# A change to a kernel

A Trainium2 kernel in raw Bass. Each change is traced through the code before it is run; then its result is given, and at the end why.

## The inputs

From the reference program:

~~~python
kernel_name = 'mk_dlrm_tower_d1_rec_r8_62ba59'
~~~

The reference program's inputs, by name, type and shape:

~~~text
dense_ctx: float32 [512, 16]
ids: int32 [512, 32]
tbl_0: float32 [1250, 16]
tbl_1: float32 [125000, 16]
tbl_2: float32 [125000, 16]
tbl_3: float32 [1000, 16]
tbl_4: float32 [1000, 16]
tbl_5: float32 [12500, 16]
tbl_6: float32 [12500, 16]
tbl_7: float32 [1250, 16]
tbl_8: float32 [12500, 16]
tbl_9: float32 [12500, 16]
tbl_10: float32 [12500, 16]
tbl_11: float32 [12500, 16]
tbl_12: float32 [12500, 16]
tbl_13: float32 [125000, 16]
tbl_14: float32 [12500, 16]
tbl_15: float32 [1250, 16]
tbl_16: float32 [125000, 16]
tbl_17: float32 [12500, 16]
tbl_18: float32 [1250, 16]
tbl_19: float32 [1250, 16]
tbl_20: float32 [1000, 16]
tbl_21: float32 [125000, 16]
tbl_22: float32 [125000, 16]
tbl_23: float32 [12500, 16]
tbl_24: float32 [1000, 16]
tbl_25: float32 [1250, 16]
tbl_26: float32 [1000, 16]
tbl_27: float32 [12500, 16]
tbl_28: float32 [1250, 16]
tbl_29: float32 [1000, 16]
tbl_30: float32 [1250, 16]
tbl_31: float32 [12500, 16]
W_top1: float32 [208, 512]
b_top1: float32 [512]
W_top2: float32 [512, 256]
b_top2: float32 [256]
W_top3: float32 [256, 1]
L0_rec_W0: float32 [32, 32, 64]
L0_rec_W1: float32 [32, 64, 64]
L0_rec_W2: float32 [32, 64, 64]
~~~

## The kernel

This version passes the check below.

~~~python
from contextlib import ExitStack
import numpy as np
import concourse.bass as bass
from concourse import mybir
F32 = mybir.dt.float32
BF16 = mybir.dt.bfloat16
I32 = mybir.dt.int32
ALU = mybir.AluOpType
ACT = mybir.ActivationFunctionType
AX_X = mybir.AxisListType.X
B, M, D, H = 512, 32, 16, 64
P = 128
CH = 512
PAIR = 2 * CH
S = PAIR // D
DC = D // 2
NP = B // S
NR = NP // 2
FH = M // 2
OUT1, OUT2, NCTX = 512, 256, 16
T1 = 5
FLAT = T1 - 1
T2 = M * H // P
PARTS = 3
DMA_TILES = (3, 4, 5, 6, 7, 8, 9, 10, 11, 12, 13, 14, 15)
KEPT_TILES = tuple(t for t in range(T2) if t not in DMA_TILES)
ORDER2 = (3, 4, 6, 0, 5, 7, 9, 1, 8, 10, 12, 2, 11, 13, 14, 15)
ORDER3 = DMA_TILES + KEPT_TILES
POOL_TILES = {("L2", 0): (5, 8, 11), ("L3", 0): (5, 8, 11, 14, 0),
              ("L2", 1): (5, 8, 11), ("L3", 1): (5, 8, 11, 14, 0)}
DVE_SLOTS = 6
POOL_SLOTS = 4
BC_SLOTS = 3
GATHERS_FIRST = 11
PAD_AT, TURN_AT, HI_AT, REST_AT, MID_AT, LO_AT, KEEP_AT = 1, 3, 4, 7, 8, 9, 9
WARM_UPS = (14, 9, 12)
WARM_FROM = 6
AHEAD = (12, 13, 14)
TOWER2_AT, TOWER3_AT = (4, 7), 11
ADD_AT = 8
SUM3_AT = 4
def fill_order():
    order = []
    for j in range(2):
        order += [("bc", j, t) for t in ORDER2 if t in KEPT_TILES]
        order += [("rep", j + 1, 0)] + [("shift", j + 1, t) for t in range(FLAT)]
    return order + [("none", 2, 0)] * (-len(order) % BC_SLOTS)
FILLS = fill_order()
REAL_FILLS = [x for x in FILLS if x[0] != "none"]
FIRST_FILLS = 1 + FLAT
COPIES = [x for x in FILLS if x[0] in ("bc", "rep")]
PRODUCTS = [(layer, j, t) for j in range(2) for layer, order in (("L2", ORDER2), ("L3", ORDER3)) for t in order]
DVE_PRODUCTS = [x for x in PRODUCTS if x[2] not in POOL_TILES[x[:2]]]
POOL_PRODUCTS = [x for x in PRODUCTS if x[2] in POOL_TILES[x[:2]]]
assert len(AHEAD) == BC_SLOTS
assert len(DVE_PRODUCTS) % DVE_SLOTS == 0 and len(POOL_PRODUCTS) % POOL_SLOTS == 0
assert all(("L2", j, ORDER2[-1]) in DVE_PRODUCTS and ("L3", j, ORDER3[-1]) in DVE_PRODUCTS for j in range(2))
assert all(x in DVE_PRODUCTS for x in PRODUCTS if x[0] == "L2" and x[2] in KEPT_TILES)
def interaction_tower(nc, ids, starts, table, sel, ident, w0a, w0b, w1, w2, ctx_t,
                      wt1, bt1, wt2, bt2, wt3, x_dram, out):
    with ExitStack() as ctx:
        def sb(name, shape, dt=F32):
            return ctx.enter_context(nc.sbuf_tensor(name, shape, dt))
        def sem(name):
            return ctx.enter_context(nc.semaphore(name))
        idx = sb("idx", [P, FH], I32)
        starts_sb = sb("starts_sb", [P, FH], I32)
        rows = sb("rows", [P, FH], I32)
        emb = sb("emb", [P, 2, FH, D])
        emb_pad = sb("emb_pad", [P, DC, 2 * M])
        sel_sb = sb("sel_sb", [PARTS * M, sel.shape[1]], BF16)
        id_sb = sb("id_sb", [P, S])
        x_hi = sb("x_hi", [2 * M, CH], BF16)
        x_mid = sb("x_mid", [2 * M, CH], BF16)
        x_lo = sb("x_lo", [2 * M, CH], BF16)
        x_rest = sb("x_rest", [2 * M, CH])
        xp = sb("xp", [PARTS * M, 2, PAIR], BF16)
        x_rep = sb("x_rep", [P, PAIR])
        first_rest = sb("first_rest", [2 * M, PAIR])
        x_all = sb("x_all", [2 * M, CH])
        x_swap = sb("x_swap", [2 * M, CH])
        x_bc = sb("x_bc", [P, T2, PAIR])
        xk1 = sb("xk1", [P, PAIR])
        xk2 = sb("xk2", [P, PAIR])
        z1 = sb("z1", [P, T1, PAIR])
        z = sb("z", [P, DVE_SLOTS, PAIR])
        zp = sb("zp", [P, POOL_SLOTS, PAIR])
        relu = sb("relu", [P, 2, CH])
        sums = sb("sums", [P, 3, B])
        w0_sb = sb("w0_sb", [P, T1, H])
        w0b_sb = sb("w0b_sb", [P, FLAT, H])
        w1_sb = sb("w1_sb", [P, T2, H])
        w2_sb = sb("w2_sb", [P, T2, H])
        wt1a_sb = sb("wt1a_sb", [P, OUT1])
        wt1b_sb = sb("wt1b_sb", [H + NCTX, OUT1])
        wt1c_sb = sb("wt1c_sb", [P, OUT1])
        wt2_sb = sb("wt2_sb", [P, OUT1 // P, OUT2])
        wt3_sb = sb("wt3_sb", [P, OUT2 // P])
        bt1_sb = sb("bt1_sb", [P, OUT1 // P])
        bt2_sb = sb("bt2_sb", [P, OUT2 // P])
        h_a = sb("h_a", [P, B])
        h_b = sb("h_b", [H + NCTX, B])
        h1 = z1[:, 0:2, :].rearrange("p a (c b) -> p (a c) b", b=B)
        h2 = z1[:, 2, :].rearrange("p (c b) -> p c b", b=B)
        upper = z1[0:H, 3:5, :].rearrange("p a (c b) -> p (a c) b", b=B)[:, 0:3, :]
        y_sb = z1[0:1, 4, B:2 * B]
        assert PARTS == 3 and PAIR == 2 * CH
        acc = ctx.enter_context(nc.psum_tensor("acc", [P, 2, CH], F32))
        bc = ctx.enter_context(nc.psum_tensor("bc", [P, BC_SLOTS, PAIR], F32))
        s_idx = sem("idx_loaded")
        s_zero = sem("padding_zeroed")
        s_rows = sem("rows_numbered")
        s_padded = sem("rows_padded")
        s_go = sem("gathers_may_start")
        s_nearly = sem("all_but_last_of_first_rows_gathered")
        s_gathered = sem("rows_gathered")
        s_const = sem("x_constants_loaded")
        s_w = sem("layer_weights_loaded")
        s_wt = sem("tower_weights_loaded")
        s_w0 = sem("w0_folded")
        s_first_turned = sem("first_pair_turned")
        s_first_hi = sem("first_pair_hi_split")
        s_first_rest = sem("first_pair_rest_left")
        s_first_mid = sem("first_pair_mid_split")
        s_first_lo = sem("first_pair_lo_split")
        s_turned = sem("rows_turned")
        s_hi = sem("hi_split")
        s_rest = sem("rest_left")
        s_mid = sem("mid_split")
        s_lo = sem("lo_split")
        s_xp = [sem(f"parts_in_place_{j}") for j in range(2)]
        s_fill = sem("psum_filled")
        s_copy = sem("replica_copied")
        s_all = sem("x_all_ready")
        s_swap = sem("x_swapped")
        s_dram = sem("x_in_dram")
        s_xd = {t: sem(f"replica_{t}_loaded") for t in DMA_TILES}
        s_z1 = sem("layer1_products")
        s_z = sem("products_by_vector")
        s_zp = sem("products_by_gpsimd")
        s_used = sem("vector_products_used")
        s_zp_used = sem("gpsimd_products_used")
        s_layer1 = sem("layer1_accumulated")
        s_xk = {n: sem(f"xk{n}_ready") for n in (1, 2)}
        s_relu = {n: sem(f"relu{n}_ready") for n in (1, 2, 3)}
        s_sum = sem("dims_summed")
        s_upper = sem("upper_moved")
        s_h = sem("tower_input_ready")
        s_m1 = sem("tower1_accumulated")
        s_h1 = sem("tower1_ready")
        s_m2 = sem("tower2_accumulated")
        s_h2 = sem("tower2_ready")
        s_m3 = sem("tower3_accumulated")
        s_y = sem("y_ready")
        s_out = sem("out_written")
        block = ctx.enter_context(nc.Block())
        def filled(r, kind, j, t=0):
            return FIRST_FILLS + r * len(REAL_FILLS) + REAL_FILLS.index((kind, j, t)) + 1
        def gathered(p):
            return 16 * (WARM_FROM + FH * p)
        def relu3_read(r, j):
            return pair(r, j) + 1
        def stored(p):
            return 16 * 2 * (p + 1)
        def swapped(p):
            return 16 * 4 * (p + 1)
        def copied(r, kind, j, t=0):
            return 1 + r * len(COPIES) + COPIES.index((kind, j, t)) + 1
        def product(r, layer, j, t):
            return r * len(DVE_PRODUCTS) + DVE_PRODUCTS.index((layer, j, t)) + 1
        def pool_product(r, layer, j, t):
            return r * len(POOL_PRODUCTS) + POOL_PRODUCTS.index((layer, j, t)) + 1
        def product1(r, j, t):
            return T1 * (2 * r + j) + t + 1
        def parts(r):
            return 16 * 2 * PARTS * (r + 1)
        def used(r, layer, j, t):
            return DVE_SLOTS + product(r, layer, j, t)
        def pair(r, j):
            return 2 * r + j + 1
        tower_parts = (slice(0, B - S), slice(B - S, B))
        first_three = bc[0:PARTS * M, FILLS.index(("shift", 2, 1)) % BC_SLOTS, :]
        def chunk(c):
            return slice(c * CH, (c + 1) * CH)
        def tower1_psum(n):
            return bc[:, n // 2, (n % 2) * B:(n % 2 + 1) * B]
        def fill_slot(kind, j, t=0):
            return FILLS.index((kind, j, t)) % BC_SLOTS
        def product_slot(layer, j, t):
            return DVE_PRODUCTS.index((layer, j, t)) % DVE_SLOTS
        def pool_slot(layer, j, t):
            return POOL_PRODUCTS.index((layer, j, t)) % POOL_SLOTS
        def wait_replica(eng, r, layer, j, t):
            if t in DMA_TILES:
                eng.wait_ge(s_xd[t], 16 * 2 * pair(r, j))
            else:
                eng.wait_ge(s_copy, copied(r, "bc", j, t))
        @block.sync
        def _(sp):
            def load_indices(p):
                for g in range(2):
                    sp.dma_start(idx[g * S:(g + 1) * S, :],
                                 ids.rearrange("(p s) (g f) -> p g s f", s=S, g=2)[p, g]).then_inc(s_idx, 16)
            def place_part(n, j):
                for c in range(2):
                    sp.dma_start(xp[n * M:(n + 1) * M, j, chunk(c)],
                                 (x_hi, x_mid, x_lo)[n][c * M:(c + 1) * M, :]).then_inc(s_xp[j], 16)
            load_indices(0)
            sp.dma_start(starts_sb[:], starts).then_inc(s_idx, 16)
            sp.dma_start(sel_sb[:], sel).then_inc(s_const, 16)
            for g in range(2):
                sp.dma_start(id_sb[g * S:(g + 1) * S, :], ident).then_inc(s_const, 16)
            sp.dma_start(w0_sb[:], w0a).then_inc(s_w, 16)
            sp.dma_start(w0b_sb[:], w0b).then_inc(s_w, 16)
            sp.dma_start(w1_sb[:], w1.rearrange("m h k -> (m h) k").rearrange("(t p) k -> p t k", p=P)
                         ).then_inc(s_w, 16)
            sp.dma_start(w2_sb[:], w2.rearrange("m h k -> (m h) k").rearrange("(t p) k -> p t k", p=P)
                         ).then_inc(s_w, 16)
            sp.dma_start(wt1a_sb[:], wt1[0:P, :]).then_inc(s_wt, 16)
            sp.dma_start(wt1b_sb[:], wt1[P:P + H + NCTX, :]).then_inc(s_wt, 16)
            for q in range(2):
                sp.dma_start(wt1c_sb[q * H:(q + 1) * H, :], wt1[P:P + H, :]).then_inc(s_wt, 16)
            sp.dma_start(wt2_sb[:], wt2.rearrange("(t p) n -> p t n", p=P)).then_inc(s_wt, 16)
            sp.dma_start(wt3_sb[:], wt3).then_inc(s_wt, 16)
            sp.dma_start(bt1_sb[:], bt1).then_inc(s_wt, 16)
            sp.dma_start(bt2_sb[:], bt2).then_inc(s_wt, 16)
            sp.dma_start(h_b[H:H + NCTX, :], ctx_t).then_inc(s_wt, 16)
            def store_x(p):
                sp.wait_ge(s_all, p + 1)
                for c in range(2):
                    sp.dma_start(x_dram[p, :, chunk(c)], x_all[c * M:(c + 1) * M, :]).then_inc(s_dram, 16)
            def swap_halves():
                for q in range(0, 2 * M, M):
                    for to, of in ((q, q + M // 2), (q + M // 2, q)):
                        sp.dma_start(x_swap[to:to + M // 2, :], x_all[of:of + M // 2, :]).then_inc(s_swap, 16)
            def load_replicas(p, t):
                for q in range(2):
                    row = x_dram[p, 2 * t + q:2 * t + q + 1, :]
                    sp.dma_start(x_bc[q * H:(q + 1) * H, t, :], row.to_broadcast([H, PAIR])
                                 ).then_inc(s_xd[t], 16)
            sp.wait_ge(s_rows, 1)
            load_indices(1)
            store_x(0)
            swap_halves()
            sp.wait_ge(s_dram, stored(0))
            for t in DMA_TILES:
                load_replicas(0, t)
            def pass_(r, j, load, more):
                p = 2 * r + j
                if load:
                    sp.wait_ge(s_rows, p + 2)
                    load_indices(p + 2)
                if not more:
                    return
                for n, s_part in enumerate((s_hi, s_mid, s_lo)):
                    sp.wait_ge(s_part, p + 1)
                    place_part(n, 1 - j)
                store_x(p + 1)
                sp.wait_ge(s_dram, stored(p + 1))
                swap_halves()
                for t in DMA_TILES:
                    if ("L3", j, t) in DVE_PRODUCTS:
                        sp.wait_ge(s_z, product(r, "L3", j, t))
                    else:
                        sp.wait_ge(s_zp, pool_product(r, "L3", j, t))
                    load_replicas(p + 1, t)
            with sp.Fori(0, NR - 1) as r:
                for j in range(2):
                    pass_(r, j, True, True)
            pass_(NR - 1, 0, False, True)
            sp.wait_ge(s_y, 2)
            sp.dma_start(out.rearrange("b n -> n b"), y_sb).then_inc(s_out, 16)
            sp.wait_ge(s_out, 16)
        @block.gpsimd
        def _(pool):
            def number_rows(p):
                pool.wait_ge(s_idx, 16 * (2 * p + 3))
                nc.gpsimd.tensor_tensor(rows[:], idx[:], starts_sb[:], ALU.add).then_inc(s_rows, 1)
            def gather(j, first, last, s_done=s_gathered):
                for f in range(first, last):
                    nc.gpsimd.indirect_dma_start(
                        emb[:, j, f, :], None, table,
                        bass.IndirectOffsetOnAxis(rows[:, f:f + 1], axis=0)).then_inc(s_done, 16)
            def multiply(r, layer, j):
                xk, s_ready = (xk1, s_xk[1]) if layer == "L2" else (xk2, s_xk[2])
                pool.wait_ge(s_ready, 4 * pair(r, j))
                for which, _, t in [x for x in POOL_PRODUCTS if x[:2] == (layer, j)]:
                    wait_replica(pool, r, layer, j, t)
                    pool.wait_ge(s_zp_used, pool_product(r, layer, j, t))
                    nc.gpsimd.tensor_tensor(zp[:, pool_slot(layer, j, t), :], x_bc[:, t, :], xk[:],
                                            ALU.mult).then_inc(s_zp, 1)
            def pass_(r, j, more):
                multiply(r, "L2", j)
                if more:
                    p = 2 * r + j + 2
                    pool.wait_ge(s_gathered, gathered(p - 1))
                    number_rows(p)
                    pool.wait_ge(s_padded, 2 * (p - 1))
                    pool.wait_ge(s_rows, p + 1)
                    nc.gpsimd.sem_inc(s_go, 1)
                    gather(j, 0, GATHERS_FIRST)
                multiply(r, "L3", j)
                if more:
                    gather(j, GATHERS_FIRST, FH)
            number_rows(0)
            pool.wait_ge(s_rows, 1)
            gather(0, 0, FH - WARM_FROM, s_nearly)
            gather(0, FH - WARM_FROM, FH)
            pool.wait_ge(s_gathered, gathered(0))
            pool.wait_ge(s_nearly, 16 * (FH - WARM_FROM))
            number_rows(1)
            pool.wait_ge(s_rows, 2)
            gather(1, 0, FH)
            with pool.Fori(0, NR - 1) as r:
                for j in range(2):
                    pass_(r, j, True)
            for j in range(2):
                pass_(NR - 1, j, False)
        @block.scalar
        def _(act):
            def copy_bc(r, j, t):
                act.wait_ge(s_z, product(r, "L2", j, t))
                nc.scalar.activation(x_bc[:, t, :], bc[:, fill_slot("bc", j, t), :], ACT.Copy).then_inc(s_copy, 1)
            def copy_rep(r, j):
                act.wait_ge(s_fill, filled(r, "rep", j))
                nc.scalar.activation(x_rep[:], bc[:, fill_slot("rep", j), :], ACT.Copy).then_inc(s_copy, 1)
            def pad(j):
                padded = emb_pad[:].rearrange("p d (c g f) -> p g d c f", c=2, g=2)
                for g in range(2):
                    nc.scalar.activation(padded[g * S:(g + 1) * S, g, :, :, :],
                                         emb[g * S:(g + 1) * S, j, :, :].rearrange("p f (c d) -> p d c f", c=2),
                                         ACT.Copy).then_inc(s_padded, 1)
            def split_hi(n, at):
                act.wait_ge(s_turned, n)
                nc.scalar.activation(x_hi[:], acc[0:2 * M, at, :], ACT.Copy).then_inc(s_hi, 1)
            def keep_x(at):
                nc.scalar.activation(x_all[:], acc[0:2 * M, at, :], ACT.Copy).then_inc(s_all, 1)
            def split_mid(n):
                act.wait_ge(s_rest, n)
                nc.scalar.activation(x_mid[:], x_rest[:], ACT.Copy).then_inc(s_mid, 1)
            def evacuate(layer, at):
                if layer < 3:
                    xk = (xk1, xk2)[layer - 1]
                    for c in range(2):
                        for half in range(2):
                            nc.scalar.activation(xk[half * H:(half + 1) * H, c * CH:(c + 1) * CH],
                                                 acc[c * H:(c + 1) * H, at, :], ACT.Relu).then_inc(s_xk[layer], 1)
                nc.scalar.activation(relu[:, at, :], acc[:, at, :], ACT.Relu).then_inc(s_relu[layer], 1)
            def move_upper(part):
                act.wait_ge(s_sum, 3 * NP - 2 + part)
                cols, layers = tower_parts[part], slice(0, 3 - part)
                nc.scalar.activation(upper[:, layers, cols], sums[H:P, layers, cols], ACT.Copy).then_inc(s_upper, 1)
            def tower1(part):
                cols = tower_parts[part]
                for n in range(OUT1 // P):
                    act.wait_ge(s_m1, (OUT1 // P) * part + n + 1)
                    nc.scalar.activation(h1[:, n, cols], tower1_psum(n)[:, cols], ACT.Relu,
                                         bias=bt1_sb[:, n:n + 1]).then_inc(s_h1, 1)
            def tower2_and_3(part):
                cols = tower_parts[part]
                for n in range(OUT2 // P):
                    act.wait_ge(s_m2, (OUT2 // P) * part + n + 1)
                    nc.scalar.activation(h2[:, n, cols], bc[:, 2, n * B:(n + 1) * B][:, cols], ACT.Relu,
                                         bias=bt2_sb[:, n:n + 1]).then_inc(s_h2, 1)
                act.wait_ge(s_m3, part + 1)
                nc.scalar.activation(y_sb[:, cols], acc[0:1, 0, cols], ACT.Copy).then_inc(s_y, 1)
            def pass_(r, j, more, last=False):
                for n, t in enumerate(ORDER2):
                    if t in KEPT_TILES:
                        copy_bc(r, j, t)
                    if last and n == 7:
                        move_upper(0)
                    if more and n == PAD_AT:
                        act.wait_ge(s_gathered, gathered(2 * r + j + 1))
                        pad(1 - j)
                    if more and n == HI_AT:
                        split_hi(pair(r, j), 1 - j)
                    if more and n == MID_AT:
                        split_mid(pair(r, j))
                    if more and n == KEEP_AT:
                        act.wait_ge(s_rest, pair(r, j))
                        act.wait_ge(s_dram, stored(2 * r + j))
                        act.wait_ge(s_swap, swapped(2 * r + j))
                        keep_x(1 - j)
                if more:
                    copy_rep(r, j + 1)
                act.wait_ge(s_used, used(r, "L2", j, ORDER2[-1]))
                evacuate(2, j)
                if more:
                    act.wait_ge(s_layer1, 2 * pair(r, j + 1))
                    evacuate(1, 1 - j)
                if last:
                    act.wait_ge(s_wt, 16 * 9)
                    tower1(0)
                    move_upper(1)
                    tower2_and_3(0)
                act.wait_ge(s_used, used(r, "L3", j, ORDER3[-1]))
                evacuate(3, j)
            nc.scalar.sem_inc(s_relu[3], 1)
            act.wait_ge(s_zero, 1)
            act.wait_ge(s_nearly, 16 * (FH - WARM_FROM))
            act.wait_ge(s_gathered, gathered(0))
            pad(0)
            for c in range(2):
                act.wait_ge(s_first_turned, c + 1)
                nc.scalar.activation(xp[0:PARTS * M, 0, chunk(c)], first_three[:, chunk(c)], ACT.Copy
                                     ).then_inc(s_first_hi, 1)
            for c in range(2):
                act.wait_ge(s_first_rest, c + 1)
                nc.scalar.activation(xp[0:2 * M, 0, chunk(c)], first_rest[:, chunk(c)], ACT.Copy
                                     ).then_inc(s_first_mid, 1)
            for c in range(2):
                kept = nc.scalar.activation(x_all[c * M:(c + 1) * M, :], first_three[0:M, chunk(c)], ACT.Copy)
            kept.then_inc(s_all, 1)
            copy_rep(-1, 2)
            act.wait_ge(s_layer1, 2)
            evacuate(1, 0)
            with act.Fori(0, NR - 1) as r:
                for j in range(2):
                    pass_(r, j, True)
            pass_(NR - 1, 0, True)
            pass_(NR - 1, 1, False, True)
            tower1(1)
            tower2_and_3(1)
        @block.vector
        def _(dve):
            def subtract_hi(n, at):
                dve.wait_ge(s_hi, n)
                nc.vector.tensor_tensor(x_rest[:], acc[0:2 * M, at, :], x_hi[:], ALU.subtract).then_inc(s_rest, 1)
            def split_lo(n):
                dve.wait_ge(s_mid, n)
                nc.vector.tensor_tensor(x_lo[:], x_rest[:], x_mid[:], ALU.subtract).then_inc(s_lo, 1)
            def sum_dims(layer, n, j, p):
                dve.wait_ge(s_relu[layer], n)
                nc.vector.tensor_reduce(sums[:, layer - 1, bass.ts(p, S)],
                                        relu[:, j, :].rearrange("p (d b) -> p b d", b=S),
                                        AX_X, ALU.add).then_inc(s_sum, 1)
            def multiply1(r, j):
                dve.wait_ge(s_copy, copied(r, "rep", j))
                for t in range(FLAT):
                    dve.wait_ge(s_fill, filled(r, "shift", j, t))
                    nc.vector.tensor_tensor(z1[:, t, :], bc[:, fill_slot("shift", j, t), :], x_rep[:],
                                            ALU.mult).then_inc(s_z1, 1)
                dve.wait_ge(s_all, 2 * r + j + 1)
                dve.wait_ge(s_swap, swapped(2 * r + j))
                nc.vector.tensor_tensor(z1[0:2 * M, FLAT, 0:CH], x_all[:], x_swap[:], ALU.mult).then_inc(s_z1, 1)
            def multiply(r, layer, j, t):
                dve.wait_ge(s_used, product(r, layer, j, t))
                out_z = z[:, product_slot(layer, j, t), :]
                if layer == "L2" and t in KEPT_TILES:
                    dve.wait_ge(s_fill, filled(r, "bc", j, t))
                    x = bc[:, fill_slot("bc", j, t), :]
                else:
                    wait_replica(dve, r, layer, j, t)
                    x = x_bc[:, t, :]
                nc.vector.tensor_tensor(out_z, x, (xk1 if layer == "L2" else xk2)[:], ALU.mult).then_inc(s_z, 1)
            def add_chunks(part):
                dve.wait_ge(s_upper, part + 1)
                dve.wait_ge(s_sum, 3 * NP - 2 + part)
                cols = tower_parts[part]
                for n, dst in list(enumerate((h_a[0:H, cols], h_a[H:P, cols], h_b[0:H, cols])))[:3 - part]:
                    nc.vector.tensor_tensor(dst, sums[0:H, n, cols], upper[:, n, cols], ALU.add).then_inc(s_h, 1)
            def layer2(r, j, steps, turn=False):
                if 0 in steps:
                    dve.wait_ge(s_xk[1], 4 * pair(r, j))
                for n in steps:
                    if ("L2", j, ORDER2[n]) in DVE_PRODUCTS:
                        multiply(r, "L2", j, ORDER2[n])
                    if turn and n == REST_AT:
                        subtract_hi(pair(r, j), 1 - j)
                    if turn and n == LO_AT:
                        split_lo(pair(r, j))
            def layers1_and_3(r, j, more):
                if more:
                    multiply1(r, j + 1)
                dve.wait_ge(s_xk[2], 4 * pair(r, j))
                for n, t in enumerate(ORDER3):
                    if ("L3", j, t) in DVE_PRODUCTS:
                        multiply(r, "L3", j, t)
                    if n == 1:
                        sum_dims(2, pair(r, j), j, 2 * r + j)
                    if more and n == 4:
                        sum_dims(1, pair(r, j + 1), 1 - j, 2 * r + j + 1)
                    if not more and n == ADD_AT:
                        add_chunks(1)
            def round_(r, more):
                layer2(r, 0, range(SUM3_AT + 1, T2), True)
                layers1_and_3(r, 0, True)
                layer2(r, 1, range(SUM3_AT + 1))
                sum_dims(3, relu3_read(r, 0), 0, 2 * r)
                layer2(r, 1, range(SUM3_AT + 1, T2), more)
                if not more:
                    add_chunks(0)
                layers1_and_3(r, 1, more)
                if more:
                    layer2(r + 1, 0, range(SUM3_AT + 1))
                sum_dims(3, relu3_read(r, 1), 1, 2 * r + 1)
            nc.vector.memset(emb_pad[:], 0.0).then_inc(s_zero, 1)
            dve.wait_ge(s_w, 16 * 4)
            for q, rows, t in ((M, M, 0), (2 * M, 2 * M, 0), (0, M, 1)):
                w, wb = w0_sb[q:q + rows, t:FLAT, :], w0b_sb[q:q + rows, t:, :]
                nc.vector.tensor_tensor(w, w, wb, ALU.add).then_inc(s_w0, 1)
            for c in range(2):
                dve.wait_ge(s_first_hi, c + 1)
                nc.vector.tensor_tensor(first_rest[:, chunk(c)], first_three[0:2 * M, chunk(c)],
                                        xp[0:2 * M, 0, chunk(c)], ALU.subtract).then_inc(s_first_rest, 1)
            for c in range(2):
                dve.wait_ge(s_first_mid, c + 1)
                nc.vector.tensor_tensor(xp[0:M, 0, chunk(c)], first_rest[0:M, chunk(c)],
                                        xp[0:M, 0, chunk(c)], ALU.subtract).then_inc(s_first_lo, 1)
            multiply1(-1, 2)
            layer2(0, 0, range(SUM3_AT + 1))
            sum_dims(1, 1, 0, 0)
            with dve.Fori(0, NR - 1) as r:
                round_(r, True)
            round_(NR - 1, False)
        @block.tensor
        def _(pe):
            def keep_warm(times, unused):
                for _ in range(times):
                    nc.tensor.matmul(unused, sel_sb[:, 0:P], sel_sb[:, 0:CH], start=True, stop=True)
            def turn_first_pair():
                pe.wait_ge(s_padded, 2)
                for c in range(2):
                    for dd, part in np.ndindex(DC, PARTS):
                        q = c * DC + dd
                        mm = nc.tensor.matmul(first_three[part * M:(part + 1) * M, q * S:(q + 1) * S],
                                              emb_pad[:, dd, c * M:(c + 1) * M], id_sb[:], start=True, stop=True)
                    mm.then_inc(s_first_turned, 1)
            def turn(p, at):
                pe.wait_ge(s_padded, 2 * (p + 1))
                for dd in range(DC):
                    mm = nc.tensor.matmul(acc[0:2 * M, at, dd * S:(dd + 1) * S], emb_pad[:, dd, :],
                                          id_sb[:], start=True, stop=True)
                mm.then_inc(s_turned, 1)
            def replicate(slot, kind, j, t):
                n = {"rep": 0, "shift": 1 + t, "bc": 1 + FLAT + t}[kind]
                for c in range(2):
                    mm = nc.tensor.matmul(bc[:, slot, c * CH:(c + 1) * CH], sel_sb[:, n * P:(n + 1) * P],
                                          xp[:, j % 2, c * CH:(c + 1) * CH], start=True, stop=True)
                mm.then_inc(s_fill, 1)
            def fill(r, n):
                if FILLS[n % len(FILLS)][0] == "none":
                    return
                before = n - BC_SLOTS
                if FILLS[before][0] == "none":
                    before -= BC_SLOTS
                kind, j, t = FILLS[before]
                if kind in ("bc", "rep"):
                    pe.wait_ge(s_copy, copied(r, kind, j, t))
                if kind == "shift":
                    pe.wait_ge(s_z1, product1(r, j, t))
                kind, j, t = FILLS[n % len(FILLS)]
                if kind == "rep":
                    pe.wait_ge(s_xp[j % 2], parts(r))
                replicate(n % BC_SLOTS, kind, j, t)
            def fill_after(r, kind, j, t, more):
                n = FILLS.index((kind, j, t)) + BC_SLOTS
                if more or n < FILLS.index(("rep", 2, 0)):
                    fill(r, n)
            def accumulate(zt, w, at, first, last):
                for c in range(2):
                    mm = nc.tensor.matmul(acc[c * H:(c + 1) * H, at, :], w, zt[:, chunk(c)],
                                          start=first, stop=last)
                return mm
            def accumulate_flat(j):
                for c in range(2):
                    rows = slice(c * M, (c + 1) * M)
                    nc.tensor.matmul(acc[c * H:(c + 1) * H, j % 2, :], w0_sb[rows, FLAT, :],
                                     z1[rows, FLAT, 0:CH], start=False, stop=True).then_inc(s_layer1, 1)
            def layer23(r, layer, j, t, n):
                w = (w1_sb if layer == "L2" else w2_sb)[:, t, :]
                if (layer, j, t) in DVE_PRODUCTS:
                    pe.wait_ge(s_z, product(r, layer, j, t))
                    zt, s_done = z[:, product_slot(layer, j, t), :], s_used
                else:
                    pe.wait_ge(s_zp, pool_product(r, layer, j, t))
                    zt, s_done = zp[:, pool_slot(layer, j, t), :], s_zp_used
                accumulate(zt, w, j, n == 0, n == T2 - 1).then_inc(s_done, 1)
            def layer1(r, j, more):
                fill_after(r, "rep", j, 0, more)
                for t in range(FLAT):
                    pe.wait_ge(s_z1, product1(r, j, t))
                    accumulate(z1[:, t, :], w0_sb[:, t, :], j % 2, t == 0, False)
                    fill_after(r, "shift", j, t, more)
                pe.wait_ge(s_z1, product1(r, j, FLAT))
                accumulate_flat(j)
                if j == 2:
                    for n, (kind, _, _) in enumerate(FILLS):
                        if kind == "none":
                            fill(r, n + BC_SLOTS)
            def tower1(part):
                cols = tower_parts[part]
                below = slice(H if part else 0, H + NCTX)
                pe.wait_ge(s_h, 3 + 2 * part)
                for n in range(OUT1 // P):
                    dst = tower1_psum(n)[:, cols]
                    nc.tensor.matmul(dst, wt1a_sb[:, n * P:(n + 1) * P], h_a[:, cols], start=True, stop=False)
                    mm = nc.tensor.matmul(dst, wt1b_sb[below, n * P:(n + 1) * P], h_b[below, cols], start=False,
                                          stop=(part == 0))
                    if part == 0:
                        mm.then_inc(s_m1, 1)
            def tower1_last_pair():
                cols = tower_parts[1]
                pe.wait_ge(s_sum, 3 * NP)
                for n in range(OUT1 // P):
                    nc.tensor.matmul(tower1_psum(n)[:, cols], wt1c_sb[:, n * P:(n + 1) * P], sums[:, 2, cols],
                                     start=False, stop=True).then_inc(s_m1, 1)
            def tower2(part, n):
                cols = tower_parts[part]
                for c in range(OUT1 // P):
                    pe.wait_ge(s_h1, (OUT1 // P) * part + c + 1)
                    mm = nc.tensor.matmul(bc[:, 2, n * B:(n + 1) * B][:, cols], wt2_sb[:, c, n * P:(n + 1) * P],
                                          h1[:, c, cols], start=(c == 0), stop=(c == OUT1 // P - 1))
                mm.then_inc(s_m2, 1)
            def tower3(part):
                cols = tower_parts[part]
                for c in range(OUT2 // P):
                    pe.wait_ge(s_h2, (OUT2 // P) * part + c + 1)
                    mm = nc.tensor.matmul(acc[0:1, 0, cols], wt3_sb[:, c:c + 1], h2[:, c, cols],
                                          start=(c == 0), stop=(c == OUT2 // P - 1))
                mm.then_inc(s_m3, 1)
            def pass_(r, j, more, last=False):
                pe.wait_ge(s_relu[1], pair(r, j))
                for n, t in enumerate(ORDER2):
                    layer23(r, "L2", j, t, n)
                    if t in KEPT_TILES and FILLS[FILLS.index(("bc", j, t)) + BC_SLOTS][0] == "bc":
                        fill_after(r, "bc", j, t, more)
                    if n in AHEAD and (more or j == 0):
                        fill(r, FILLS.index(("rep", j + 1, 0)) + AHEAD.index(n))
                    if not last and n == TURN_AT:
                        pe.wait_ge(s_relu[3], relu3_read(r, j - 1))
                        turn(2 * r + j + 1, 1 - j)
                if not last:
                    pe.wait_ge(s_all, 2 * r + j + 2)
                    layer1(r, j + 1, more)
                if last:
                    pe.wait_ge(s_wt, 16 * 9)
                    pe.wait_ge(s_copy, copied(r, "bc", j, KEPT_TILES[-1]))
                    tower1(0)
                pe.wait_ge(s_relu[2], pair(r, j))
                for n, t in enumerate(ORDER3):
                    layer23(r, "L3", j, t, n)
                    if last and n in TOWER2_AT:
                        tower2(0, TOWER2_AT.index(n))
                    if last and n == TOWER3_AT:
                        tower3(0)
            pe.wait_ge(s_const, 16 * 3)
            pe.wait_ge(s_nearly, 16 * (FH - WARM_FROM))
            keep_warm(WARM_UPS[0], bc[:, 0, 0:CH])
            turn_first_pair()
            keep_warm(WARM_UPS[1], bc[:, 0, 0:CH])
            pe.wait_ge(s_first_lo, 2)
            for n, (kind, j, t) in enumerate(FILLS):
                if (kind, j) == ("rep", 2) or (kind, j) == ("shift", 2) and t < BC_SLOTS - 1:
                    if (kind, t) == ("shift", 1):
                        pe.wait_ge(s_all, 1)
                    mm = replicate(n % BC_SLOTS, kind, j, t)
            pe.wait_ge(s_w, 16 * 4)
            pe.wait_ge(s_w0, 3)
            nc.tensor.sem_inc(s_used, DVE_SLOTS)
            nc.tensor.sem_inc(s_zp_used, POOL_SLOTS)
            layer1(-1, 2, True)
            keep_warm(WARM_UPS[2], acc[:, 1, :])
            with pe.Fori(0, NR - 1) as r:
                for j in range(2):
                    pass_(r, j, True)
            pass_(NR - 1, 0, False)
            pass_(NR - 1, 1, False, True)
            tower1(1)
            tower1_last_pair()
            for n in range(OUT2 // P):
                tower2(1, n)
            tower3(1)
def selections():
    q = np.arange(P)
    rows = [q % M]
    rows += [(q % M + 4 * t + q // M) % M for t in range(FLAT)]
    rows += [2 * t + q // H for t in range(T2)]
    return np.concatenate([(np.arange(PARTS * M)[:, None] % M == r[None, :]) for r in rows], axis=1)
def kernel(**inputs):
    import ml_dtypes
    import concourse.bacc as bacc
    from concourse.bass_utils import run_bass_kernel_spmd
    nc = bacc.Bacc("TRN2", target_bir_lowering=False, num_devices=1)
    arrays = {}
    def give(name, a):
        a = np.ascontiguousarray(a)
        arrays[name] = a
        return nc.dram_tensor(name, a.shape, mybir.dt.from_np(a.dtype), kind="ExternalInput").ap()
    w0 = np.asarray(inputs["L0_rec_W0"])
    m = np.arange(M)
    shift = np.arange(M // 2 + 1)[:, None]
    direct = w0[m[None, :], (m[None, :] + shift) % M]
    mirror = w0[(m[None, :] + shift) % M, m[None, :]]
    tiled = [a[:16].reshape(4, P, H).transpose(1, 0, 2) for a in (direct, mirror)]
    last = direct[M // 2, np.arange(P) % M][:, None, :]
    starts = np.cumsum([0] + [inputs[f"tbl_{f}"].shape[0] for f in range(M - 1)]).astype(np.int32)
    args = [
        give("ids_dram", inputs["ids"]),
        give("starts_dram", np.repeat(starts.reshape(2, FH), S, axis=0)),
        give("table_dram", np.concatenate([inputs[f"tbl_{f}"] for f in range(M)], axis=0)),
        give("sel_dram", selections().astype(ml_dtypes.bfloat16)),
        give("ident_dram", np.eye(S, dtype=np.float32)),
        give("w0a_dram", np.concatenate([tiled[0], last], axis=1)),
        give("w0b_dram", tiled[1]),
        give("w1_dram", inputs["L0_rec_W1"]),
        give("w2_dram", inputs["L0_rec_W2"]),
        give("ctx_dram", np.asarray(inputs["dense_ctx"]).T),
        give("wt1_dram", inputs["W_top1"]),
        give("bt1_dram", np.asarray(inputs["b_top1"]).reshape(OUT1 // P, P).T),
        give("wt2_dram", inputs["W_top2"]),
        give("bt2_dram", np.asarray(inputs["b_top2"]).reshape(OUT2 // P, P).T),
        give("wt3_dram", np.asarray(inputs["W_top3"]).reshape(OUT2 // P, P).T),
    ]
    out = nc.dram_tensor("out_dram", (B, 1), F32, kind="ExternalOutput").ap()
    x_dram = nc.dram_tensor("x_dram", (NP, M, PAIR), F32).ap()
    interaction_tower(nc, *args, x_dram, out)
    return run_bass_kernel_spmd(nc, [arrays], core_ids=[0]).results[0]["out_dram"]
~~~

## The check

Each version is built for the chip and then run in the instruction-level simulator with its race detector on. The run must end, and the outputs must be finite and agree with the reference within bounds. A version can fail by a data race, a semaphore race, a deadlock, NaN or inf, wrong values, a read of memory that it has not written, or a refusal by the build. The simulator fills memory that was never written with NaN and refuses most reads of bytes that still belong to an earlier tile. The race detector takes semaphore waits and drains, with what follows from them, as order. Queue order serves between TensorE's matmuls and transposes, except in the row-tile case below; on another engine it does not order a compute instruction's write after an earlier compute instruction's read, whatever the distance. It also counts as data races, when nothing orders them, two engines on one PSUM bank and 32-partition quadrant, reads included; two matmuls from different row tiles of one tiling mode into one bank and quadrant; and two Pool instructions in which different Q7 cores both read or both write the same 16 partitions, the cores being counted from each operand's start partition. A wait on an engine's compute instruction covers its earlier compute instructions. Most reads of SBUF or PSUM bytes last written under another tensor's name are refused, padding included.

## Change 1, to the kernel above

~~~diff
--- before.py
+++ after.py
@@ -398,6 +398,7 @@
                 evacuate(3, j)
             nc.scalar.sem_inc(s_relu[3], 1)
             act.wait_ge(s_zero, 1)
+            nc.scalar.activation(x_rep[:, 0:2 * M], emb_pad[:, 0, :], ACT.Copy)
             act.wait_ge(s_nearly, 16 * (FH - WARM_FROM))
             act.wait_ge(s_gathered, gathered(0))
             pad(0)
~~~

### Trace

1. The diff has one hunk. It adds one ScalarE `activation` Copy in the `act` prologue, after `act.wait_ge(s_zero, 1)` and before `act.wait_ge(s_nearly, ...)`. It reads `emb_pad[:, 0, :]` and writes `x_rep[:, 0:2 * M]`, both in SBUF. It carries no `then_inc`. No PSUM bank, semaphore count or allocation changes.

2. Shapes and legality. S = 1024 // 16 = 64, DC = 8, M = 32. `emb_pad` is [128, 8, 64] fp32, so `emb_pad[:, 0, :]` is [128, 64], bytes 0..255 of each partition. `x_rep` is [128, 1024] fp32, so `x_rep[:, 0:64]` is [128, 64]. The shapes and dtypes match, both operands start at partition 0, and ScalarE reads and writes SBUF. The operands are legal.

3. Is the source written before the read? The vector block begins with `nc.vector.memset(emb_pad[:], 0.0).then_inc(s_zero, 1)`, under the name `emb_pad`, over the whole tensor. The new copy stands behind `act.wait_ge(s_zero, 1)`. That wait orders the read after the memset, and the values read are zeros, not NaN.

4. Who writes the source bytes next? `pad(0)`, on the same engine, is the next pair of engine instructions. Its view is `emb_pad[:].rearrange("p d (c g f) -> p g d c f", c=2, g=2)`, with f = 64 / 4 = 16.
For g = 0 it writes partitions 0..63, every d in 0..7, columns c*32 + 0..15, that is 0..15 and 32..47.
For g = 1 it writes partitions 64..127, columns 16..31 and 48..63.
At d = 0 both writes fall inside what the new copy reads: all 128 partitions, d = 0, columns 0..63. This is a write after a read on ScalarE.

5. Does anything order that write after the new read? Between them stand two waits.
`act.wait_ge(s_nearly, 16 * (FH - WARM_FROM))` waits for 16 * 10 = 160. Only `gather(0, 0, FH - WARM_FROM, s_nearly)` increments it, through DMAs issued from GpSimd.
`act.wait_ge(s_gathered, gathered(0))` waits for 16 * 6 = 96, from `gather(0, FH - WARM_FROM, FH)`.
Those gathers follow `pool.wait_ge(s_rows, 1)`, which follows `number_rows(0)` and its wait for `s_idx` >= 48, met by the sync DMAs of the indices and `starts`. No link of this chain waits on a ScalarE instruction.

6. Could another increment carry the order? The copy has no `then_inc`. `nc.scalar.sem_inc(s_relu[3], 1)` is issued before the copy and cannot cover it. A wait on a later ScalarE compute instruction would cover the copy, but the first ScalarE increment after it is `s_padded`, attached to the `pad(0)` writes themselves. No drain lies between. Only queue order remains, and the check states that on an engine other than TensorE queue order does not order a write after an earlier read, whatever the distance. The Trainium skill, page "PSUM — Partial Sum Buffer", says the ScalarE queue is strict FIFO, and also that a completion signal comes from an increment attached to the engine instruction; this copy has none. The pair is unordered on every schedule.

7. The destination. The next writer of `x_rep` is `copy_rep(-1, 2)`, after `act.wait_ge(s_fill, filled(-1, "rep", 2))`. Is this write after write ordered? That fill comes from TensorE's `replicate`, behind `pe.wait_ge(s_first_lo, 2)`, and earlier `turn_first_pair` has `pe.wait_ge(s_padded, 2)`. `s_padded` reaches 2 through the two `pad(0)` instructions, which come after the new copy on ScalarE, and a wait on them covers the earlier copy. The chain closes this one.

8. Readers of `x_rep`. `multiply1(-1, 2)` waits on `s_copy` >= `copied(-1, "rep", 2)`. COPIES has 3 + 1 + 3 + 1 = 8 entries with ("rep", 2, 0) at index 7, so the value is 1 - 8 + 7 + 1 = 1, the first `copy_rep`. It overwrites all 1024 columns, so the 64 zero columns never reach a product. Values are unchanged.

9. Later trips. The added line is outside every loop and runs once. `pad(1)` in the first pass follows prologue waits such as `s_first_turned`, which descend from `s_padded` >= 2, so later writes to `emb_pad` are ordered after the copy. With no increment added, every semaphore threshold stays as it was, and no new wait can block.

10. Weighing. The build, the initialisation of the source, the `x_rep` overwrite, the values and the semaphore counts all close. What stays open is step 6: the read of `emb_pad[:, 0, :]` against the first `pad(0)` write to partitions 0..63, columns 0..15 and 32..47, with only unrelated DMA waits between. The numbers would probably still be right, but the race detector is expected to report this pair in the prologue as a data race.

Verdict before the run: it fails with a data race (chance of passing: 4 in 100).

### Result

The version failed with a data race.

~~~text
RaceCondition: Single-core race (core 0)
WRITE(emb_pad) without proper synchronization with prior op READ(emb_pad) which is Activation instruction #1, but this WRITE is only synchronized with Activation instructions through #0.
Prior Instruction I-1013 : ACT Activation wait:S[padding_zeroed]>=1 out=[dt.float32@x_rep_set:[[1024, 128], [1, 64]]] in=[dt.float32@emb_pad_set:[[512, 128], [1, 64]], 0, 1, 0] func=ActivationFunctionType.Copy 
Current Instruction I-1016 : ACT Activation wait:S[rows_gathered]>=96 out=[dt.float32@emb_pad_set:[[512, 64], [32, 16], [1, 16]]] in=[dt.float32@emb_set:[[512, 64], [1, 8], [8, 2], [16, 16]], 0, 1, 0] func=ActivationFunctionType.Copy  update:S[rows_padded]++1
~~~

## Trying a fix

Step 6 found this fault. Prior instruction I-1013, Activation #1, is the added copy without an increment; current I-1016 is the first `pad(0)` write, ordered only through #0. The repair gives the copy a counted completion that ScalarE awaits before `pad(0)`; a separate semaphore keeps other counts.

~~~diff
--- before.py
+++ after.py
@@ -154,4 +154,5 @@
         s_y = sem("y_ready")
         s_out = sem("out_written")
+        s_zeros_read = sem("zeros_read")
         block = ctx.enter_context(nc.Block())
         def filled(r, kind, j, t=0):
@@ -399,5 +400,6 @@
             nc.scalar.sem_inc(s_relu[3], 1)
             act.wait_ge(s_zero, 1)
-            nc.scalar.activation(x_rep[:, 0:2 * M], emb_pad[:, 0, :], ACT.Copy)
+            nc.scalar.activation(x_rep[:, 0:2 * M], emb_pad[:, 0, :], ACT.Copy).then_inc(s_zeros_read, 1)
+            act.wait_ge(s_zeros_read, 1)
             act.wait_ge(s_nearly, 16 * (FH - WARM_FROM))
             act.wait_ge(s_gathered, gathered(0))
~~~

The copy increments `s_zeros_read` when it completes, and ScalarE waits for 1 before either `pad(0)` write, so both writes follow the read. The later `copy_rep(-1, 2)` write to `x_rep` is covered too. The semaphore has one increment and one wait, outside every loop, so no other threshold moves and the wait needs only the copy, already released by `s_zero`. A second fault hidden behind the first is a small remaining risk. Chance of passing: 96 in 100.

The patched version passed the check.

The run confirms that the copy's increment and the wait clear the reported race; the patched version was not run on a chip. The patch cures the fault for the check and keeps the whole change. It gives up only the freedom of ScalarE to go on before the copy completes. The new wait could also stand directly before `pad(0)`, after the two gather waits. No unpatched numbers were obtained.

## Why change 1 failed

The deciding rule comes from the check's description: off TensorE, queue order does not order a write after an earlier read. Before the change the first `pad(0)` had no earlier reader of `emb_pad`, and `act.wait_ge(s_zero, 1)` ordered it after the memset.

A chip would not be harmed: whatever the copy reads lands in `x_rep[:, 0:64]`, which `copy_rep(-1, 2)` overwrites in full before `multiply1` reads it.

On a chip. Only the checker objects to this; by the code and the pages no harm to the result on a chip follows (not run).

The trace in hindsight. The forecast was right: steps 4, 5 and 6 decided it, and they hold. Step 7, the ordering of the later `x_rep` write, is not tested alone: the first run stopped at the `emb_pad` race, and in the patched version the new wait orders that write as well. The patched version passed with the copy's write to `x_rep` in place, which bears out step 8 on the values there. The remark in step 10 about the numbers of the unpatched version was not run.

To carry over. When a read of a buffer is added ahead of a write to the same bytes by compute instructions of one engine other than TensorE, follow each wait between them back to its increments. Unless one descends from the read or from a compute instruction of that engine between the two, or a drain stands there, expect the race detector to report the pair.
